# A change to a kernel

A Trainium2 kernel in raw Bass. Each change is traced through the code before it is run; then its result is given, and at the end why.

## The kernel

This version passes the check below. Parts that the changes do not touch are left out, as marked.

~~~python
from contextlib import ExitStack
import concourse.bass as bass
from concourse import mybir
F32 = mybir.dt.float32
BF16 = mybir.dt.bfloat16
ALU = mybir.AluOpType
ACT = mybir.ActivationFunctionType
AX = mybir.AxisListType
P = 128
LEVELS = 3
MAX_LEVELS = 2
BANK = 512
# ... lines 13 to 19 left out
HALF = 64
# ... lines 21 to 24 left out
class Batch:
    def __init__(self, c):
        self.c = c
    def __add__(self, n):
        return Batch(self.c + n)
    def times(self, f, extra=0):
        return f * self.c + extra
    def uses(self, f, extra=0, ring=2):
        return f * (self.c // ring) + extra
    @property
    def index(self):
        return self.c
    def slot(self, ring=2):
        return self.c % ring
# ... lines 39 to 41 left out
class Chain:
    def __init__(self, eng, sem):
        self.eng, self.sem, self.n = eng, sem, 0
# ... lines 45 to 52 left out
def flamingo_kernel(nc, x, ctx_in, mask, g_xattn, g_ffn, Wq, bq, Wk, bk, Wv, bv, W_gate, W_qkv, out):
    B, T, C = x.shape
    H = W_gate.shape[0]
    DX = T // H
    DF = C // H
    PT = C // P
    GROUPS = 4
    HP = H // 2
    NP = len(PAIRS)
    MAX_X = NP * (DX + 1)
    ROWS_X = MAX_X + MAX_LEVELS
    assert T == P and C == PT * P and ROWS_X <= HALF and NP * DF == MAX_ROW
    assert P // GROUPS >= 2 * DX + 2 and H == GROUPS * GROUPS
    XATTN_SCALE = float(DX) ** -0.5
    FFN_SCALE = float(DF) ** -0.5
    pairs = nc.dram_tensor("pairs", (B, 2, NP, DX, 2, HP, C), BF16).ap()
    aug_pairs = nc.dram_tensor("aug_pairs", (B, 2, NP, C), BF16).ap()
    qf_levels = nc.dram_tensor("qf_levels", (B, LEVELS, DF, H, T), BF16).ap()
    with ExitStack() as stack:
        def sb(name, shape, dt=F32):
            return stack.enter_context(nc.sbuf_tensor(name, shape, dt))
        def sem(name):
# ... lines 75 to 87 stand in the diff
        ident_bf = sb("ident_bf", [P, P], BF16)
        causal_bf = sb("causal_bf", [P, P], BF16)
        ones_row = sb("ones_row", [1, P])
        half_power = sb("half_power", [P, 1])
        first_head = sb("first_head", [P, H])
        w_rows = sb("w_rows", [P, 3, P])
        wqkv_rows = sb("wqkv_rows", [P, 3 * C // P, C])
        wgate_rows = sb("wgate_rows", [H, C])
        wT = sb("wT", [P, 3, P])
        bias_rows = sb("bias_rows", [1, 2, P])
        bias_perm = sb("bias_perm", [1, 2, P])
        bias_col = sb("bias_col", [P, 2])
        bv_all = sb("bv_all", [P, P])
        gates_in = sb("gates_in", [P, 2])
        gates = sb("gates", [P, 2])
        mask_rows = sb("mask_rows", [B * PT, P])
        mask_col = sb("mask_col", [P, B * PT])
        mask_gate = sb("mask_gate", [P, B * PT])
        mask_b = sb("mask_b", [B, C])
        aug_f = sb("aug_f", [B, 2, C])
        aug_r = sb("aug_r", [B, 2, C])
        aug_levels = sb("aug_levels", [B, 2, LEVELS, C], BF16)
        wfT = sb("wfT", [P, PT, 3 * C + H])
        xs = sb("xs", [P, B, C])
# ... lines 112 to 116 left out
        xn = sb("xn", [P, C])
# ... lines 118 to 121 left out
        v_sum = sb("v_sum", [P, PT, P])
# ... lines 123 to 126 left out
        neg_max = sb("neg_max", [P, 2, 2, HP * PT])
# ... lines 128 to 161 left out
        S = {}
        for name in (
            "weights_in bias_in gates_in bv_in maskrow_in mask_in qkv_in "
            "const_ready pool_chain dve_chain fill_ready ones_in causal_ready w_transposed w_copied "
            "wf_transposed wf_copied "
            "bias_ordered bias_mm bias_copied tanh_done aug_ready maskT_mm maskcol_ready aug_written vcols_zero vcols_ready "
            "norm_stats rstd_ready xn_ready qk_mm v_mm qk_copied v_added qk_masked qk_high qk_resid qk_mid qk_low v_ready "
            "scores_max max_taken max_split maxT_mm maxT_copied scores_exp exp_done pv_done pv_copied "
            "outT_mm attn_normed attnT_mm x_updated "
# ... lines 171 to 187 left out
        def schedule(cross_step, causal_step):
            for s in range(-4, B + 2):
                cross_step(Batch(s))
            for s in range(1, B + 1):
# ... lines 192 to 194 left out
        JOIN = B + 1
# ... lines 196 to 201 left out
        K_AHEAD = 6
        K_COL, G_COL, V_COL = C, 2 * C, 2 * C + H
        FFN_WEIGHTS = 4
        FROM_SP = 2
        def ffn_weights_due(s):
            return s.c - FFN_WEIGHTS if 0 <= s.c - FFN_WEIGHTS < 4 else None
        def live(b):
            return 0 <= b.c < B
# ... lines 210 to 216 left out
        def load_max(eng, b):
            if not live(b):
                return
            eng.wait_ge(S["maxT_copied"], b.times(1, 1))
            for par in range(2):
                first = par * HALF + MAX_X
                eng.dma_start(stacks[first:first + MAX_LEVELS, b.slot(RING), 0],
# ... lines 224 to 227 left out
        def _(sp):
# ... lines 229 to 247 left out
            for pair, level, n in K_RUNS:
                sp.dma_start(aug_pairs[:, 1, pair:pair + n], aug_levels[:, 1, level:level + 1].to_broadcast([B, n, C]))\
                    .then_inc(S["aug_written"], DMA)
            def load_inputs(b):
# ... lines 252 to 258 left out
                if b.c + 2 < B:
# ... lines 260 to 269 left out
            def load_stack(b):
# ... lines 271 to 276 left out
                for par in range(2):
                    first = par * HALF
                    sp.dma_start(stacks[first:first + NP * DX, b.slot(RING)].rearrange("p s h c -> p s (h c)"),
                                 pairs[b.index][:, :, :, par].rearrange("s n d h c -> (n d) s (h c)"))\
                        .then_inc(stack_in[b.slot(RING)], DMA)
                    first += NP * DX
                    for side in range(2):
                        sp.dma_start(stacks[first:first + NP, b.slot(RING), side],
# ... lines 285 to 343 left out
            for i in range(2):
                sp.wait_ge(levels_out[i], B // 2 * LEVEL_DMAS * DMA)
                sp.wait_ge(f_levels_out[i], B // 2 * PT * DMA)
            sp.wait_ge(S["aug_written"], 2 * LEVELS * DMA)
            sp.wait_ge(out_written, B * DMA)
        @block.gpsimd
        def _(pool):
# ... lines 351 to 357 left out
            def inverse_std(r, mv, ready, signal, b):
                pool.wait_ge(ready, b.times(1, 1))
                chain(nc.gpsimd.tensor_scalar(r, mv[:, 1:2], EPS, None, ALU.add))
                nc.gpsimd.tensor_tensor(r, r, half_power[:, :], ALU.pow).then_inc(signal, 1)
            def place_values(b):
                pool.wait_ge(S["v_added"], b.times(1, 1))
# ... lines 364 to 373 left out
                for t in range(PT):
                    for slot in range(2):
                        dst = v_cols[:, b.slot(V_RING), t, :, :].rearrange("p (r s j) x -> p r s j x", s=2, j=GROUPS)
                        src = v_sum[:, t, :].rearrange("p (r s j d) -> p r s j d", s=2, j=GROUPS, d=DX)
# ... lines 378 to 391 left out
            def cross_step(s):
# ... lines 393 to 396 left out
                for new in entering(s):
                    levels = qk_levels[:, new.slot()]
                    pool.wait_ge(S["qk_copied"], new.times(2, 2))
# ... lines 400 to 422 left out
            def causal_step(s):
# ... lines 424 to 443 left out
                if live(before):
                    pool.wait_ge(S["f_y_ready"], before.times(1, 1))
                    nc.gpsimd.tensor_tensor(xs[:, before.index, :], y_f[:, :], xs[:, before.index, :], ALU.add)\
# ... lines 447 to 449 left out
        def _(pe):
# ... lines 451 to 453 left out
            for n in range(3):
                last = nc.tensor.transpose(psum[:, BANK_A, n * P:(n + 1) * P], w_rows[:, n, :], ident[:, :])
            last.then_inc(S["w_transposed"], 1)
            pe.wait_ge(S["bias_ordered"], 2)
            for n in range(2):
                last = mm(psum[:, BANK_B, n:n + 1], bias_perm[0:1, n, :], ones_row[0:1, 0:1], start=True, stop=True)
            last.then_inc(S["bias_mm"], 1)
            pe.wait_ge(S["w_copied"], 3)
            def turn_mask():
                pe.wait_ge(S["maskrow_in"], DMA)
                nc.tensor.transpose(psum[:, bank_max[0], 0:B * PT], mask_rows[:, :], ident[0:B * PT, 0:B * PT])\
                    .then_inc(S["maskT_mm"], 1)
            def project_k(b, turned):
                if live(turned):
                    pe.wait_ge(S["maxT_copied"], turned.times(1, 1))
                pe.wait_ge(in_loaded[b.slot(RING)], b.uses(2 * DMA, 2 * DMA, RING))
                reached(pe, S["v_added"], b, 1)
                mm(psum[:, BANK_C, C:2 * C], wT[:, 1, :], ctx[:, b.slot(RING), :], start=True, stop=True)\
                    .then_inc(S["qk_mm"], 1)
            def project_q(b, turned):
                pe.wait_ge(S["xn_ready"], b.times(1, 1))
                if turned:
                    pe.wait_ge(S["maxT_copied"], turned.times(1, 1))
# ... lines 477 to 484 stand in the diff
                last.then_inc(S["v_mm"], 1)
            def max_free(b, h):
                if h == 0:
                    pe.wait_ge(stack_in[b.slot(RING)], b.uses(STACK_DMAS * DMA, STACK_DMAS * DMA, RING))
                reached(pe, S["max_taken"], b, H, h + 1 - len(bank_max))
            def max_scores(b, h, t):
                first = h % 2 * HALF
                last = mm(psum[:, bank_max[b.times(H, h) % len(bank_max)], t * C:(t + 1) * C],
                          stacks[first:first + MAX_X, b.slot(RING), 0, h // 2, t * P:(t + 1) * P],
# ... lines 494 to 504 stand in the diff
                                    max_levels[:, :, :, :].rearrange("p r l x -> p (r l x)"),
                                    ident_bf[:, :]).then_inc(S["maxT_mm"], 1)
            def exp_free(b, h):
                if h == 0:
                    if b.c == 0:
                        pe.wait_ge(S["ones_in"], 2 * DMA)
                    pe.wait_ge(max_in[b.slot()], b.uses(2 * DMA, 2 * DMA))
                reached(pe, S["exp_done"], b, H, h - 1)
            def exp_scores(b, h, t):
                first = h % 2 * HALF
                last = mm(psum[:, bank_exp[h % 2], t * C:(t + 1) * C],
                          stacks[first:first + ROWS_X, b.slot(RING), 1, h // 2, t * P:(t + 1) * P],
                          stacks[first:first + ROWS_X, b.slot(RING), 0, h // 2, :], start=True, stop=True)
                if t == PT - 1:
                    last.then_inc(S["scores_exp"], 1)
            def value_product(b, quad, t):
                region = quad // 2
                if t == 0:
                    pe.wait_ge(S["exp_done"], b.times(H, GROUPS * (quad + 1)))
                    if quad == 0:
                        pe.wait_ge(S["v_ready"], b.times(1, 1))
                        reached(pe, S["pv_copied"], b, 1)
                for j in range(GROUPS):
                    last = mm(psum[j * 32:(j + 1) * 32, BANK_PV, region * C:(region + 1) * C],
                              v_cols[:, b.slot(V_RING), t, GROUPS * quad + j, :],
                              probs[:, quad % 2, j, t * C:(t + 1) * C],
                              start=(quad % 2 == 0 and t == 0), stop=(quad % 2 == 1 and t == PT - 1),
                              skip_group_check=True)
                if t == PT - 1:
                    last.then_inc(S["pv_done"], 1)
# ... lines 535 to 540 stand in the diff
                        last = nc.tensor.transpose(psum[:, bank_outputs(b), n * P:(n + 1) * P],
                                                   pv_out[:, r * C + t * P:r * C + (t + 1) * P], ident[:, :])
# ... lines 543 to 548 stand in the diff
                    last = nc.tensor.transpose(psum[:, bank_back(b), t * P:(t + 1) * P], attn_t[:, t, :], ident[:, :])
                last.then_inc(S["attnT_mm"], 1)
            def turn_ffn_weights(s, part):
# ... lines 552 to 569 stand in the diff
                    b, e = lagged(s, h, LAG, H)
                    quad, j = divmod(e, GROUPS)
                    if live(nxt):
                        max_free(nxt, h)
                    if live(b):
                        exp_free(b, e)
                    for t in range(PT):
                        if live(nxt):
                            max_scores(nxt, h, t)
                        if live(b):
                            exp_scores(b, e, t)
                    if j % 2:
                        b, q = (b + -1, GROUPS - 1) if quad == 0 else (b, quad - 1)
                        if live(b):
# ... lines 584 to 615 stand in the diff
                        f_project_kg(Batch(0))
                    if at == (-2, 4):
                        f_turn_x(Batch(1))
                    if at == (-2, 7):
                        f_project_q(Batch(1))
                    if at == (-2, 11):
                        f_turn_k(Batch(0))
                    if at == (-2, 13):
                        f_project_kg(Batch(1))
                        f_project_v(Batch(1))
                    if at in ((-1, 1), (-1, 3), (-1, 5), (-1, 7)):
                        f_max_scores(Batch(0), h // 2)
                    if at == (-1, 6):
                        f_turn_x(Batch(2))
                    if at == (-1, 9):
                        f_project_q(Batch(2))
                    if at == (-1, 10):
                        f_turn_max(Batch(0))
                    if at == (-1, 11):
                        f_project_kg(Batch(2))
# ... lines 636 to 643 left out
            def bank_turn_x(b):
                return BANK_C if b.c == 0 else BANK_B
            def f_turn_x(b):
                pe.wait_ge(S["f_xn"], b.times(1, 1))
                if b.c == 0:
                    pe.wait_ge(S["maxT_copied"], B - 1)
# ... lines 650 to 652 left out
            def f_project_kg(b):
                reached(pe, S["f_k_selected"], b, 1)
                pe.wait_ge(S["f_xnT"], b.times(1, 1))
                for c in range(PT):
                    last = mm(psum[:, BANK_A, 0:C + H], xnT[:, c, :], wfT[:, c, K_COL:K_COL + C + H],
                              start=(c == 0), stop=(c == PT - 1))
                last.then_inc(S["f_kg_mm"], 1)
            def f_project_v(b):
                pe.wait_ge(S["f_q_copied"], b.times(1, 1))
                for c in range(PT):
                    last = mm(psum[:, BANK_C, C:2 * C], xnT[:, c, :], wfT[:, c, V_COL:V_COL + C],
                              start=(c == 0), stop=(c == PT - 1))
                last.then_inc(S["f_v_mm"], 1)
            def f_project_q(b):
                pe.wait_ge(S["f_xnT"], b.times(1, 1))
                reached(pe, S["f_v_selected"], b, 1)
                if b.c < 2:
                    pe.wait_ge(S["maxT_copied"], B - 1 + b.c)
                for t in range(PT):
                    for c in range(PT):
                        last = mm(psum[:, BANK_C, t * T:(t + 1) * T], wfT[:, c, t * P:(t + 1) * P], xnT[:, c, :],
# ... lines 674 to 681 left out
            def f_max_scores(b, n):
# ... lines 683 to 685 left out
                if n == (0 if b.c < 1 else 1):
                    reached(pe, S["f_maxT_copied"], b, 1)
                    if b.c == 1:
                        pe.wait_ge(S["x_updated"], B - 1)
# ... lines 690 to 711 left out
            def f_value_product(b):
                pe.wait_ge(S["f_masked"], b.times(4, 4))
                if b.c == 0:
                    pe.wait_ge(S["attn_normed"], B)
# ... lines 716 to 719 left out
            def f_turn_outputs(b):
                pe.wait_ge(S["f_pv_copied"], b.times(1, 1))
                for j in range(GROUPS):
                    last = nc.tensor.transpose(psum[:, BANK_B, j * P:(j + 1) * P], pvf_out[:, j * T:(j + 1) * T],
                                               ident[:, :])
                last.then_inc(S["f_outT_mm"], 1)
            def f_units(s):
                before, nxt, new = s + -1, s + 1, s + 3
                for n in range(4):
                    if live(s):
                        f_exp_scores(s, n)
                    if live(nxt):
                        f_max_scores(nxt, n)
                    if n == 0 and s.c == 0:
                        turn_outputs(Batch(B - 1))
                    if n == 2 and live(new):
                        f_turn_x(new)
            def f_after_units(s):
                before, nxt, nxt2, new = s + -1, s + 1, s + 2, s + 3
# ... lines 739 to 744 left out
                if live(nxt):
                    f_turn_max(nxt)
# ... lines 747 to 752 left out
                if live(new):
                    f_project_v(new)
            def causal_step(s):
                f_units(s)
                f_after_units(s)
            schedule(cross_step, causal_step)
        @block.scalar
        def _(act):
            def copy(dst, src, bias=0.0, scale=1.0, function=ACT.Copy):
                return nc.scalar.activation(dst, src, function, bias=bias, scale=scale)
            for n, w in enumerate((Wq, Wk, Wv)):
                act.dma_start(w_rows[:, n, :], w).then_inc(S["weights_in"], DMA)
            for n, v in enumerate((bq, bk)):
                act.dma_start(bias_rows[:, n, :], v.rearrange("(a n) -> a n", a=1)).then_inc(S["bias_in"], DMA)
            act.wait_ge(S["bias_in"], 2 * DMA)
            for n, scale in enumerate((XATTN_SCALE, 1.0)):
                copy(bias_perm[:, n, :].rearrange("a (d r h) -> a d r h", r=2, h=HP),
                     bias_rows[:, n, :].rearrange("a (h r d) -> a d r h", r=2, d=DX), scale=scale).then_inc(S["bias_ordered"], 1)
            act.wait_ge(S["bias_mm"], 1)
            for n in range(2):
# ... lines 773 to 778 stand in the diff
                        last = b + -1
                        act.wait_ge(max_in[last.slot()], last.uses(2 * DMA, 2 * DMA))
                    copy(max_rows[:, :], psum[0:MAX_LEVELS * H * PT, BANK_C, 0:P // 2].bitcast(BF16))\
                        .then_inc(S["maxT_copied"], 1)
                def copy_ffn_weights(part):
                    act.wait_ge(S["wf_transposed"], part + 1)
# ... lines 785 to 800 stand in the diff
                        act.wait_ge(S["bias_copied"], 2)
                    act.wait_ge(S["qk_mm"], b.times(2, 2 if b.c < K_AHEAD else 2 - n))
                    if n == 1:
                        reached(act, S["qk_masked"], b, 1)
                    copy(qk_raw[:, n, :], psum[:, BANK_C, n * C:(n + 1) * C], bias=bias_col[:, n:n + 1],
                         function=ACT.Identity).then_inc(S["qk_copied"], 1)
                for h in range(H):
                    b, e = lagged(s, h, LAG, H)
                    quad, j = divmod(e, GROUPS)
                    if h == 15 and live(before):
                        act.wait_ge(S["pv_done"], before.times(4, 4))
                        copy(pv_out[:, :], psum[:, BANK_PV, :]).then_inc(S["pv_copied"], 1)
                    if live(b):
                        act.wait_ge(S["scores_exp"], b.times(H, e + 1))
                        if j == 0:
# ... lines 816 to 833 stand in the diff
                                    last = new + -2
# ... lines 835 to 846 stand in the diff
                        write_k_levels(act, Batch(0))
                    if h == 7 and s.c == -4:
                        act.wait_ge(S["maskT_mm"], 1)
                        copy(mask_col[:, :], psum[:, bank_max[0], 0:B * PT]).then_inc(S["maskcol_ready"], 1)
                    if h == 15 and s.c == -3:
# ... lines 852 to 863 stand in the diff
                    if at == (-2, 5):
                        f_copy_x(Batch(1))
                    if at == (-2, 6):
                        f_weigh_heads(Batch(0))
                    if at == (-2, 8):
                        f_copy_q(Batch(1))
                        f_high_q(Batch(1))
                    if at == (-2, 12):
                        f_copy_k(Batch(0))
                        f_mid_q(Batch(1))
                    if at == (-2, 14):
                        f_copy_logit(Batch(1))
                    if at == (-1, 2):
                        f_weigh_heads(Batch(1))
                    if at == (-1, 7):
                        f_copy_x(Batch(2))
                    if at == (-1, 10):
                        f_copy_q(Batch(2))
                        f_copy_max(Batch(0))
                        f_high_q(Batch(2))
# ... lines 884 to 890 left out
            def f_weigh_heads(b):
                act.wait_ge(S["f_logit"], b.times(1, 1))
                nc.scalar.activation(gate_e[:, :], neg_logit[:, :], ACT.Exp, bias=top_neg[:, 0:1], scale=-1.0,
                                     accum_out=gate_sum[:, 0:1]).then_inc(S["f_gate_e"], 1)
            def f_copy_x(b):
                act.wait_ge(S["f_xnT_mm"], b.times(1, 1))
                copy(xnT[:, :, :], psum[:, BANK_C if b.c == 0 else BANK_B, 0:PT * T].rearrange("p (c t) -> p c t", c=PT))\
                    .then_inc(S["f_xnT"], 1)
            def f_copy_q(b):
                act.wait_ge(S["f_q_mm"], b.times(1, 1))
                reached(act, S["f_q_low"], b, 1)
                copy(qf_f[:, :], psum[:, BANK_C, 0:PT * T]).then_inc(S["f_q_copied"], 1)
            def f_copy_logit(b):
                act.wait_ge(S["f_kg_mm"], b.times(1, 1))
                copy(neg_logit[:, :], psum[:, BANK_A, C:C + H], scale=-1.0).then_inc(S["f_logit_in"], 1)
            def f_high_q(b):
# ... lines 907 to 910 left out
                copy(qf_lev[:, 0, :], qf_f[:, :]).then_inc(S["f_q_high"], 1)
            def f_mid_q(b):
                act.wait_ge(S["f_q_resid"], b.times(1, 1))
                copy(qf_lev[:, 1, :], qf_rest[:, :]).then_inc(S["f_q_mid"], 1)
            def f_copy_max(b):
# ... lines 916 to 919 left out
                copy(maxf_rows[:, :], psum[0:MAX_LEVELS * H, bank_max_f(b, 1), 0:P // 2].bitcast(BF16))\
                    .then_inc(S["f_maxT_copied"], 1)
            def f_copy_values(b):
                act.wait_ge(S["f_pv_done"], b.times(1, 1))
                copy(pvf_out[:, :], psum[:, BANK_PV, :]).then_inc(S["f_pv_copied"], 1)
            def f_copy_k(b):
                act.wait_ge(S["f_kT_mm"], b.times(1, 1))
                copy(kf_stack[:, b.slot(RING), :], psum[0:ROWS, bank_max_f(b, 0), 0:T // 2].bitcast(BF16))\
                    .then_inc(S["f_kT"], 1)
            def causal_step(s):
                before, nxt, nxt2, new = s + -1, s + 1, s + 2, s + 3
# ... lines 931 to 941 left out
                if live(nxt):
                    f_copy_max(nxt)
# ... lines 944 to 954 left out
        def _(dve):
# ... lines 956 to 958 left out
            def copy_weights():
                dve.wait_ge(S["w_transposed"], 1)
                v.tensor_scalar(wT[:, 0, :].rearrange("p (d r h) -> p h r d", r=2, h=HP),
                                psum[:, BANK_A, 0:P].rearrange("p (h r d) -> p h r d", r=2, h=HP),
                                XATTN_SCALE, None, ALU.mult).then_inc(S["w_copied"], 1)
                v.tensor_copy(wT[:, 1, :].rearrange("p (d r h) -> p h r d", r=2, h=HP),
                              psum[:, BANK_A, P:2 * P].rearrange("p (h r d) -> p h r d", r=2, h=HP)).then_inc(S["w_copied"], 1)
                v.tensor_copy(wT[:, 2, :], psum[:, BANK_A, 2 * P:3 * P]).then_inc(S["w_copied"], 1)
# ... lines 967 to 985 left out
            def normalise(b, dst, mv, r, signal):
                v.tensor_scalar(dst[:, :], xs[:, b.index, :], mv[:, 0:1], r, ALU.subtract, ALU.mult)\
                    .then_inc(signal, 1)
            def normalise_outputs(part, b, mark=None):
                rows = psum[:, bank_outputs(b), :].rearrange("p (g j x) -> p g j x", g=2 * PT, j=GROUPS)
                if part == 0:
                    dve.wait_ge(S["outT_mm"], b.times(1, 1))
                    return chain.mark(v.reciprocal(recip[:, :].rearrange("p (g j s) -> p g j s", g=2 * PT, j=GROUPS),
                                                   rows[:, :, :, 2 * DX:2 * DX + 2]))
                chain.passed(mark)
                if part == 1:
                    return chain.mark(v.tensor_tensor(
                        recip_g[:, :].rearrange("p (t n) -> p t n", t=PT), recip[:, :].rearrange("p (t n) -> p t n", t=PT),
                        mask_gate[:, bass.ds(b.times(PT), PT)].unsqueeze(2).to_broadcast([P, PT, 2 * 8]), ALU.mult))
                dst = attn_t[:, :, :].rearrange("p t (r s j d) -> p (t r) s j d", r=2, s=2, j=GROUPS)
                scale = recip_g[:, :].rearrange("p (g j s) -> p g j s", g=2 * PT, j=GROUPS)
                for slot in range(2):
                    last = v.tensor_tensor(dst[:, :, slot, :, :], rows[:, :, :, slot * DX:(slot + 1) * DX],
                                           scale[:, :, :, slot].unsqueeze(3).to_broadcast([P, 2 * PT, GROUPS, DX]),
                                           ALU.mult)
# ... lines 1006 to 1011 stand in the diff
                                     S["max_split"], mark)
                def moments_part(part, b, mark=None):
                    i = b.slot(RING)
                    if part == 0:
                        dve.wait_ge(x_loaded[b.slot(2 * RING)], b.uses(DMA, DMA, 2 * RING))
                    return moments(part, b, stats[:, i, :], meanvar[:, i, :], S["norm_stats"], mark)
                if live(s):
                    dve.wait_ge(S["max_taken"], s.times(H, H))
                    split = split_part(0, None)
                if s.c == -4:
                    moments_part(1, Batch(0), moments_part(0, Batch(0)))
                    copy_weights()
# ... lines 1024 to 1035 stand in the diff
                    if at == (-3, 2):
                        ramp[-3].normalise_new()
                    if at == (-3, 7):
                        ramp[-3].moments_next()
                    if at == (-2, 1):
                        ramp[-2].normalise_new()
                    if at == (-2, 4):
                        ramp[-2].rank_heads()
                        ramp[-2].first_maxima()
                    if at == (-2, 6):
                        ramp[-2].maxima()
                    if at == (-2, 7):
                        ramp[-2].values()
                    if at == (-1, 0):
                        ramp[-1].enter()
                    if at == (-1, 2):
                        ramp[-1].first_maxima()
                    if at == (-1, 6):
                        ramp[-1].maxima()
                    if at == (-1, 10):
                        ramp[-1].values()
                    if at == (0, 0):
                        ramp[0].enter()
                    if at == (0, 2):
                        ramp[0].first_maxima()
                    if at == (0, 6):
                        ramp[0].maxima()
                    if at == (0, 10):
                        ramp[0].values()
                    if h in (12, 13) and s.c > -4:
# ... lines 1066 to 1076 stand in the diff
                            reached(dve, S["v_ready"], new, 1)
                            v.tensor_tensor(v_sum[:, :, :],
                                            psum[:, BANK_C, 0:PT * P].rearrange("p (t o) -> p t o", t=PT),
                                            bv_all[:, :].unsqueeze(1).to_broadcast([P, PT, P]), ALU.add)\
                                .then_inc(S["v_added"], 1)
                    if h == 3 and s.c == -4:
                        split_mask()
                        for b in moments_due(s):
                            moments_part(1, b, moments_part(0, b))
                    if h == 15 and s.c == -3:
                        v.memset(v_cols[:, 1], 0.0).then_inc(S["vcols_zero"], 1)
                    if h == 5 and s.c == -2:
                        for n in range(2, V_RING):
                            v.memset(v_cols[:, n], 0.0).then_inc(S["vcols_zero"], 1)
                    if h == 15 and s.c == -2:
                        v.memset(one_rows[:, :], 1.0).then_inc(S["fill_ready"], 1)
                    if h == 4 and s.c == -1:
# ... lines 1094 to 1105 stand in the diff
            def lay_out_k(part, mark):
                k_rows = kf_rows[:, 0:MAX_ROW].rearrange("p (g d) -> p g d", d=DF)
                kk = kv_one[:, 0, :].unsqueeze(1)
                chain.passed(mark)
                if part == 0:
                    return chain.mark(v.tensor_copy(k_rows[:, 0:3, :], kk.to_broadcast([P, 3, DF])))
                if part == 1:
                    return chain.mark(v.tensor_tensor(kf_rest[:, :, :], kk.to_broadcast([P, 2, DF]), k_rows[:, 0:2, :],
                                                      ALU.subtract))
                if part == 2:
                    return chain.mark(v.tensor_copy(k_rows[:, 3:5, :], kf_rest[:, :, :]))
                v.tensor_tensor(k_rows[:, 5, :], kf_rest[:, 0, :], k_rows[:, 3, :], ALU.subtract).then_inc(S["f_kT_in"], 1)
            def finish(part, b, mark=None):
                rows = psum[:, BANK_B, :].rearrange("p (j g x) -> p j g x", j=GROUPS, g=GROUPS)
                if part == 0:
                    dve.wait_ge(S["f_outT_mm"], b.times(1, 1))
                    return chain.mark(v.reciprocal(recip_f[:, :].rearrange("p (j g) -> p j g", j=GROUPS), rows[:, :, :, DF]))
                reached(dve, S["f_out_ready"], b, 1)
                chain.passed(mark)
                v.tensor_tensor(y_f[:, :].rearrange("p (g j d) -> p j g d", g=GROUPS, j=GROUPS), rows[:, :, :, 0:DF],
                                recip_f[:, :].rearrange("p (j g) -> p j g", j=GROUPS).unsqueeze(3)
                                .to_broadcast([P, GROUPS, GROUPS, DF]), ALU.mult).then_inc(S["f_y_ready"], 1)
            class Causal:
                def __init__(self, s):
                    self.before, self.nxt, self.nxt2, self.new, self.new2 = s + -1, s + 1, s + 2, s + 3, s + 4
                    self.head = self.recip = self.gate = self.value = None
                def reduce_max(self, n):
                    nxt = self.nxt
                    if live(nxt):
                        dve.wait_ge(S["f_scores_max"], nxt.times(4, n + 1))
                        v.tensor_reduce(out=neg_max_f[:, n * GROUPS:(n + 1) * GROUPS],
                                        in_=psum[:, bank_max_f(nxt, n), :]
                                        .rearrange("p (h t) -> p h t", h=GROUPS), op=ALU.max, axis=AX.X, negate=True)\
                            .then_inc(S["f_max_taken"], 1)
                def split_part(self, part, mark=None):
                    if live(self.nxt):
# ... lines 1142 to 1157 left out
                def top_logit(self):
                    nxt2 = self.nxt2
                    if live(nxt2):
                        dve.wait_ge(S["f_logit_in"], nxt2.times(1, 1))
                        v.tensor_reduce(out=top_neg[:, 0:1], in_=neg_logit[:, :], op=ALU.min, axis=AX.X)\
                            .then_inc(S["f_logit"], 1)
                def rank_top(self):
                    nxt2 = self.nxt2
                    if live(nxt2):
# ... lines 1167 to 1170 left out
                        self.head = chain.mark(v.tensor_reduce(out=rank_top[:, :], in_=rank[:, :], op=ALU.max, axis=AX.X))
# ... lines 1172 to 1179 left out
                def choose_value(self):
                    nxt2 = self.nxt2
                    if live(nxt2):
                        dve.wait_ge(S["f_v_mm"], nxt2.times(1, 1))
                        if nxt2.c == 0:
                            dve.wait_ge(S["maxT_copied"], B)
                        self.choose(1, psum[:, BANK_C, C:2 * C], S["f_v_selected"])
                def choose_key(self):
                    nxt2 = self.nxt2
                    if live(nxt2):
                        dve.wait_ge(S["f_kg_mm"], nxt2.times(1, 1))
                        self.choose(0, psum[:, BANK_A, 0:C], S["f_k_selected"])
                    if live(self.before):
                        self.recip = finish(0, self.before)
                    if live(nxt2):
                        dve.wait_ge(S["f_k_selected"], nxt2.times(1, 1))
                        kv = chain.mark(v.tensor_reduce(out=kv_one[:, 0, :], in_=kv_sel[:, 0], op=ALU.add, axis=AX.X))
# ... lines 1197 to 1199 left out
                def sum_values(self):
                    nxt2 = self.nxt2
                    if live(nxt2):
                        dve.wait_ge(S["f_v_selected"], nxt2.times(1, 1))
                        self.value = chain.mark(v.tensor_reduce(out=kv_one[:, 1, :], in_=kv_sel[:, 1], op=ALU.add, axis=AX.X))
# ... lines 1205 to 1217 left out
                def maxima(self):
                    nxt, nxt2 = self.nxt, self.nxt2
# ... lines 1220 to 1223 left out
                    if live(nxt):
                        dve.wait_ge(S["f_max_taken"], nxt.times(4, 4))
# ... lines 1226 to 1230 left out
                def values(self):
# ... lines 1232 to 1236 left out
            def causal_step(s):
# ... lines 1238 to 1240 left out
                step.maxima()
                step.values()
# ... lines 1243 to 1262 left out
~~~

## The check

Each version is built for the chip and then run in the instruction-level simulator with its race detector on. The run must end, and the outputs must be finite and agree with the reference within bounds. A version can fail by a data race, a semaphore race, a deadlock, NaN or inf, wrong values, a read of memory that it has not written, or a refusal by the build. The simulator fills memory that was never written with NaN and refuses most reads of bytes that still belong to an earlier tile.

## Change 1, to the kernel above

~~~diff
--- before.py
+++ after.py
@@ -75,13 +75,33 @@
             return stack.enter_context(nc.semaphore(name))
         psum = stack.enter_context(nc.psum_tensor("psum", [P, 8, BANK], F32))
         BANK_PV, BANK_A, BANK_B, BANK_C = 4, 5, 6, 7
-        bank_max = [0, BANK_A, BANK_B]
+        bank_max = [0, 1, BANK_A, BANK_B]
         BANK_D = 1
+        JOINED = B - 3
+        class Slots:
+            def __init__(self, s):
+                late = s.c - 2 >= JOINED
+                alone = s.c < 0
+                self.outputs = 1 if late else 2
+                self.scale = (3, 5) if late else (2, 2)
+                self.back = 7 if late else 10
+                self.add = 9 if late else 10
+                self.maxima = 3 if late or s.c < 2 else 5
+                self.xn = 3 if alone else 6
+                self.q = 5 if alone else 8
+                self.values = 9 if alone else 12
+                self.v_sum = 11 if alone else 14
+                self.high = 9 if alone else 10
+                self.mid = 12 if alone else 13
         def bank_max_f(b, n):
             return BANK_D if b.c >= 1 and n % 2 else 0
         def bank_outputs(b):
+            if b.c < JOINED:
+                return BANK_C
             return BANK_PV if b.c == B - 1 else BANK_D
         def bank_back(b):
+            if b.c < JOINED:
+                return BANK_C
             return BANK_B if b.c == B - 1 else BANK_D
         bank_exp = [2, 3]
         ident = sb("ident", [P, P])
@@ -477,8 +497,10 @@
                 if b.c >= K_AHEAD:
                     pe.wait_ge(S["qk_copied"], b.times(2, 1))
                 mm(psum[:, BANK_C, 0:C], wT[:, 0, :], xn[:, :], start=True, stop=True).then_inc(S["qk_mm"], 1)
-            def project_v(b):
+            def project_v(b, out_b):
                 pe.wait_ge(S["qk_copied"], b.times(2, 2))
+                if live(out_b):
+                    pe.wait_ge(S["x_updated"], out_b.times(1, 1))
                 for t in range(PT):
                     last = mm(psum[:, BANK_C, t * P:(t + 1) * P], ctx[:, b.slot(RING), t * P:(t + 1) * P], wT[:, 2, :],
                               start=True, stop=True)
@@ -494,11 +516,17 @@
                           stacks[first:first + MAX_X, b.slot(RING), 1, h // 2, :], start=True, stop=True)
                 if t == PT - 1:
                     last.then_inc(S["scores_max"], 1)
+            def bank_c_free(s):
+                pe.wait_ge(S["v_added"], min(s.c + 4, B))
+                if K_AHEAD <= s.c + 4 < B:
+                    pe.wait_ge(S["qk_copied"], 2 * (s.c + 4) + 1)
+                if ffn_weights_due(s + -1) is not None:
+                    pe.wait_ge(S["wf_copied"], min(PT * (ffn_weights_due(s + -1) + 1), 3 * PT + 1))
             def turn_max(b):
                 pe.wait_ge(S["max_split"], b.times(1, 1))
-                pe.wait_ge(S["v_added"], min(b.c + 4, B))
-                if K_AHEAD <= b.c + 4 < B:
-                    pe.wait_ge(S["qk_copied"], 2 * (b.c + 4) + 1)
+                bank_c_free(b)
+                if live(b + -2) and bank_outputs(b + -2) == BANK_C:
+                    pe.wait_ge(S["attn_normed"], b.times(1, -1))
                 if b.c == B - 1:
                     pe.wait_ge(S["f_q_copied"], 1)
                 nc.tensor.transpose(psum[0:MAX_LEVELS * H * PT, BANK_C, 0:P // 2].bitcast(BF16),
@@ -535,6 +563,10 @@
             def turn_outputs(b):
                 reached(pe, S["x_updated"], b, 1)
                 pe.wait_ge(S["pv_copied"], b.times(1, 1))
+                if bank_outputs(b) == BANK_C:
+                    bank_c_free(b + 2)
+                if bank_outputs(b) == BANK_D:
+                    pe.wait_ge(S["max_taken"], H * B)
                 for t in range(PT):
                     for r in range(2):
                         n = t * 2 + r
@@ -543,6 +575,9 @@
                 last.then_inc(S["outT_mm"], 1)
             def turn_back(b):
                 pe.wait_ge(S["attn_normed"], b.times(1, 1))
+                if bank_back(b) == BANK_C:
+                    pe.wait_ge(S["maxT_copied"], b.times(1, 3))
+                    pe.wait_ge(S["qk_copied"], 2 * min(b.c + 3 + 4, B))
                 if b.c == B - 1:
                     pe.wait_ge(S["f_xnT"], 4)
                 for t in range(PT):
@@ -552,18 +587,20 @@
                 if part == 0:
                     pe.wait_ge(S["qkv_in"], 2 * DMA)
                 pe.wait_ge(S["x_updated"], s.c - 1)
+                pe.wait_ge(S["v_added"], s.c + 5)
                 if part < 3:
                     for c in range(PT):
                         for t in range(PT):
-                            last = nc.tensor.transpose(psum[:, BANK_D, c * C + t * P:c * C + (t + 1) * P],
+                            last = nc.tensor.transpose(psum[:, BANK_C, c * C + t * P:c * C + (t + 1) * P],
                                                        wqkv_rows[:, part * PT + t, c * P:(c + 1) * P], ident[:, :])
                 else:
                     for c in range(PT):
-                        last = nc.tensor.transpose(psum[:, BANK_D, c * H:(c + 1) * H],
+                        last = nc.tensor.transpose(psum[:, BANK_C, c * H:(c + 1) * H],
                                                    wgate_rows[:, c * P:(c + 1) * P], ident[0:H, 0:H])
                 last.then_inc(S["wf_transposed"], 1)
             def cross_step(s):
                 out_b, nxt = s + -2, s + 1
+                slots = Slots(s)
                 if s.c == -1:
                     pe.wait_ge(S["maskcol_ready"], 1)
                 for h in range(H):
@@ -584,32 +621,33 @@
                             value_product(b, q, j // 2)
                     if place(s, h) == (-2, 3):
                         f_project_v(Batch(0))
-                    if h == 3 and live(s):
+                    if h == 0 and K_AHEAD <= s.c + 4 < B:
+                        if ffn_weights_due(s + -1) is not None:
+                            pe.wait_ge(S["wf_copied"], min(PT * (ffn_weights_due(s + -1) + 1), 3 * PT + 1))
+                        project_k(s + 4, Batch(-1))
+                    if h == slots.maxima and live(s):
                         turn_max(s)
-                    if h == 11 and ffn_weights_due(s) is not None:
+                    if h == 14 and ffn_weights_due(s) is not None:
                         turn_ffn_weights(s, ffn_weights_due(s))
                     for new in entering(s):
-                        if h == 5:
+                        if h == slots.q:
                             if new.c < K_AHEAD:
                                 project_k(new, s)
                             project_q(new, s if live(s) else None)
-                        if h == 9:
-                            project_v(new)
-                    if h == H - 1 and K_AHEAD <= s.c + 5 < B:
-                        project_k(s + 5, Batch(-1))
+                        if h == slots.values:
+                            project_v(new, out_b)
                     if h == 7 and s.c == -4:
                         turn_mask()
-                    if h == 1 and live(out_b) and out_b.c < B - 1:
-                        if ffn_weights_due(s + -1) is not None:
-                            pe.wait_ge(S["wf_copied"], min(PT * (ffn_weights_due(s + -1) + 1), 3 * PT + 1))
+                    if h == slots.outputs and live(out_b) and out_b.c < B - 1:
                         turn_outputs(out_b)
-                    if h == 7 and live(out_b):
+                    if h == slots.back and live(out_b):
                         turn_back(out_b)
                     at = place(s, h)
-                    if at == (-3, 6):
+                    if at == (-3, 12):
                         pe.wait_ge(S["causal_ready"], 1)
+                        pe.wait_ge(S["x_updated"], JOINED)
                         f_turn_x(Batch(0))
-                    if at == (-3, 9):
+                    if at == (-3, 14):
                         f_project_q(Batch(0))
                     if at == (-2, 2):
                         pe.wait_ge(S["max_taken"], H * B)
@@ -773,6 +811,7 @@
                 copy(bias_col[:, n:n + 1], psum[:, BANK_B, n:n + 1]).then_inc(S["bias_copied"], 1)
             def cross_step(s):
                 before = s + -1
+                slots = Slots(s)
                 def copy_max(b):
                     act.wait_ge(S["maxT_mm"], b.times(1, 1))
                     if b.c >= 1:
@@ -785,16 +824,16 @@
                     if part == 0:
                         for c in range(PT):
                             copy(wfT[:, c, 0:C].rearrange("p (d h) -> p h d", h=H),
-                                 psum[:, BANK_D, c * C:(c + 1) * C].rearrange("p (h d) -> p h d", h=H),
+                                 psum[:, BANK_C, c * C:(c + 1) * C].rearrange("p (h d) -> p h d", h=H),
                                  scale=FFN_SCALE).then_inc(S["wf_copied"], 1)
                     elif part < 3:
                         first = K_COL if part == 1 else V_COL
                         for c in range(PT):
                             copy(wfT[:, c, first:first + C].rearrange("p (d h) -> p h d", h=H),
-                                 psum[:, BANK_D, c * C:(c + 1) * C].rearrange("p (h d) -> p h d", h=H))\
+                                 psum[:, BANK_C, c * C:(c + 1) * C].rearrange("p (h d) -> p h d", h=H))\
                                 .then_inc(S["wf_copied"], 1)
                     else:
-                        copy(wfT[:, :, G_COL:G_COL + H], psum[:, BANK_D, 0:PT * H].rearrange("p (c h) -> p c h", c=PT))\
+                        copy(wfT[:, :, G_COL:G_COL + H], psum[:, BANK_C, 0:PT * H].rearrange("p (c h) -> p c h", c=PT))\
                             .then_inc(S["wf_copied"], 1)
                 def copy_projection(b, n):
                     if b.c == 0 and n == 1:
@@ -816,18 +855,18 @@
                             reached(act, S["pv_done"], b, 4, quad - 1)
                         nc.scalar.activation(probs[:, quad % 2, j, :], psum[:, bank_exp[e % 2], :], ACT.Exp)\
                             .then_inc(S["exp_done"], 1)
-                    if h == 3 and live(s):
+                    if h == slots.maxima and live(s):
                         copy_max(s)
                         if s.c < FROM_SP:
                             load_max(act, s)
-                    if h == 13 and ffn_weights_due(s) is not None:
+                    if h == 15 and ffn_weights_due(s) is not None:
                         copy_ffn_weights(ffn_weights_due(s))
                     for new in entering(s):
-                        if h == 5:
+                        if h == slots.q:
                             if new.c < K_AHEAD:
                                 copy_projection(new, 1)
                             copy_projection(new, 0)
-                        n = h - 9
+                        n = h - slots.high
                         if n in (0, 1):
                             if n == 0:
                                 if new.c >= 2:
@@ -835,12 +874,12 @@
                                     act.wait_ge(levels_out[last.slot()], last.uses(LEVEL_DMAS * DMA, LEVEL_DMAS * DMA))
                                 act.wait_ge(S["qk_masked"], new.times(1, 1))
                             copy(qk_levels[:, new.slot(), n, 0, :], qk_f[:, n, :]).then_inc(S["qk_high"], 1)
-                        n = h - 12
+                        n = h - slots.mid
                         if n in (0, 1):
                             if n == 0:
                                 act.wait_ge(S["qk_resid"], new.times(1, 1))
                             copy(qk_levels[:, new.slot(), n, 1, :], qk_rest[:, n, :]).then_inc(S["qk_mid"], 1)
-                    if h == 0 and K_AHEAD <= s.c + 4 < B:
+                    if h == 1 and K_AHEAD <= s.c + 4 < B:
                         copy_projection(s + 4, 1)
                     if h == 7 and s.c == -3:
                         act.wait_ge(S["qk_low"], 1)
@@ -852,12 +891,12 @@
                         act.wait_ge(S["gates_in"], 2 * DMA)
                         nc.scalar.activation(gates[:, :], gates_in[:, :], ACT.Tanh).then_inc(S["tanh_done"], 1)
                     at = place(s, h)
-                    if at == (-3, 7):
+                    if at == (-3, 13):
                         f_copy_x(Batch(0))
-                    if at == (-3, 10):
+                    if at == (-3, 15):
                         f_copy_q(Batch(0))
                         f_high_q(Batch(0))
-                    if at == (-3, 13):
+                    if at == (-2, 1):
                         f_mid_q(Batch(0))
                     if at == (-2, 2):
                         f_copy_logit(Batch(0))
@@ -1006,6 +1045,7 @@
                 last.then_inc(S["attn_normed"], 1)
             def cross_step(s):
                 out_b, nxt = s + -2, s + 1
+                slots = Slots(s)
                 split = stat = norm = None
                 def split_part(part, mark):
                     return split_max(part, neg_max[:, s.slot()], [max_levels[:, :, l, :] for l in range(MAX_LEVELS)],
@@ -1024,12 +1064,12 @@
                 if live(s):
                     split_part(1, split)
                 for h in range(H):
-                    if live(nxt):
+                    if h % 2 and live(nxt):
+                        first = bank_max[nxt.times(H, h - 1) % len(bank_max)]
                         dve.wait_ge(S["scores_max"], nxt.times(H, h + 1))
-                        v.tensor_reduce(out=neg_max[:, nxt.slot(), h % 2, h // 2 * PT:(h // 2 + 1) * PT],
-                                        in_=psum[:, bank_max[nxt.times(H, h) % len(bank_max)], :]
-                                        .rearrange("p (t c) -> p t c", t=PT), op=ALU.max, axis=AX.X, negate=True)\
-                            .then_inc(S["max_taken"], 1)
+                        v.tensor_reduce(out=neg_max[:, nxt.slot(), :, h // 2 * PT:(h // 2 + 1) * PT],
+                                        in_=psum[:, first:first + 2, :].rearrange("p n (t c) -> p n t c", t=PT),
+                                        op=ALU.max, axis=AX.X, negate=True).then_inc(S["max_taken"], 2)
                     at = place(s, h)
                     if at == (-4, 12):
                         ramp[-4].moments_next()
@@ -1066,11 +1106,11 @@
                         for b in moments_due(s):
                             stat = moments_part(h - 12, b, stat)
                     for new in entering(s):
-                        if h == 3:
+                        if h == slots.xn:
                             dve.wait_ge(S["rstd_ready"], new.times(1, 1))
                             reached(dve, S["qk_mm"], new, 2)
                             normalise(new, xn, meanvar[:, new.slot(RING), :], rstd[:, new.slot(RING), :], S["xn_ready"])
-                        if h == 11:
+                        if h == slots.v_sum:
                             if new.c == 0:
                                 dve.wait_ge(S["bv_in"], DMA)
                             dve.wait_ge(S["v_mm"], new.times(1, 1))
@@ -1094,12 +1134,12 @@
                         dve.wait_ge(S["maskcol_ready"], 1)
                         dve.wait_ge(S["tanh_done"], 1)
                         v.tensor_scalar(mask_gate[:, :], mask_col[:, :], gates[:, 0:1], None, ALU.mult)
-                    if h == 3 and live(out_b):
+                    if h == slots.scale[0] and live(out_b):
                         norm = normalise_outputs(0, out_b)
                         norm = normalise_outputs(1, out_b, norm)
-                    if h == 5 and live(out_b):
+                    if h == slots.scale[1] and live(out_b):
                         normalise_outputs(2, out_b, norm)
-                    if h == 9 and live(out_b):
+                    if h == slots.add and live(out_b):
                         dve.wait_ge(S["attnT_mm"], out_b.times(1, 1))
                         v.tensor_tensor(xs[:, out_b.index, :], psum[:, bank_back(out_b), 0:C], xs[:, out_b.index, :], ALU.add)\
                             .then_inc(S["x_updated"], 1)
~~~

### Trace

1. Hunks in order.
- Header: `bank_max` goes from 3 to 4 banks (0, 1, 5, 6). `JOINED` and `Slots` are new. `bank_outputs` and `bank_back` give BANK_C (7) for b < B-3.
- PE: `project_v` gains an `x_updated` wait. `bank_c_free` is new. `turn_max`, `turn_outputs` and `turn_back` gain waits. `turn_ffn_weights` moves from bank 1 to bank 7. The schedule in h moves, and `project_k(s+4)` goes to h=0.
- ACT: weight copies read bank 7, and slots move. `f_copy_x`, `f_copy_q` and `f_mid_q` move to later slots.
- DVE: one reduce covers two heads and adds 2 to `max_taken`. The output stages move.

2. Paired reduce. At h=1 `first = bank_max[(16*nxt+0) % 4]` is 0, so banks 0:2. At h=3 the index is 2, so banks 5:7, which are A and B. Both pairs are adjacent. The input is [P,2,PT,C] and the output `neg_max[:, slot, :, ...]` is [P,2,PT]; the n axis is h%2, matching the old parity index. `assert H == GROUPS*GROUPS` makes H 16, even. The Trainium skill's advanced page says one instruction may read several PSUM banks. The operand is legal.

3. Do the reuse waits hold with steps of 2? `max_free` asks for 16b+h-3, taking `reached` by its evident meaning. For h=0 that is 16b-3; the counter takes even values, so 16b-2, meaning heads 12 and 13 of the previous batch are taken. Head 12 held bank 0: correct. For h=1, 16b-2 frees bank 1. For h=2, 16b-1 needs 16b, heads 14 and 15, banks 5 and 6. No bank is released early, and PE can issue a pair before DVE needs it. The total is 16B, so `H * B` waits are met.

4. Other users of these banks. Bias and weight setup in banks 5 and 6 precedes batch 0: PE waits `w_copied` 3, and `qk_copied` follows ACT's `bias_copied` wait. Bank 0's mask copy is followed by `maskcol_ready` at s=-1. Bank 1 outputs remain for B-3 and B-2, where `pe.wait_ge(S["max_taken"], H * B)` closes the overlap. The weights leave bank 1 altogether.

5. Bank 7 in a middle step (s >= 2, new = s+4 as the constants imply):
- h0: `project_k` writes the upper half after `v_added` s+4, and after `wf_copied` when weights came the step before.
- h1: ACT copies K, so `qk_copied` becomes 2(s+4)+1.
- h2: `turn_outputs(s-2)` waits `bank_c_free(s)`: `v_added` s+4 and that same count, plus `x_updated` s-2.
- h2: DVE scales, giving `attn_normed` s-1.
- h5: `turn_max(s)` waits `b.times(1, -1)` = s-1, exactly the batch s-2 scaling.
- h8: `project_q` waits `maxT_copied` s+1.
- h10: `turn_back` waits `maxT_copied` b+3 = s+1 and `qk_copied` 2(s+5), so Q is read.
- h12: `project_v` waits `x_updated` out_b+1 = s-1, after DVE's add.
- h14: `turn_ffn_weights` waits `v_added` s+5, after DVE's sum.
Every handover of the bank is waited for.

6. Once nothing enters, does `turn_outputs(s-2)` still know that `copy_max(s-1)` is over? At s=B-3, step B-4 has no `project_q`, but `turn_back` at h10 of that step waited `maxT_copied` B-3. PE is in order, so the read is over. For s=2, step 1 still has `project_q`.

7. Does any wait form a cycle? PE h2 needs ACT h1, which needs PE h0 and the preceding masking. DVE h6 `xn_ready` precedes PE h8; its `qk_mm` wait of 2*new is met by the previous Q, because K comes before Q for each batch. PE h10 needs ACT h5 and h8 and DVE h2. PE h12 needs DVE h10, which needs PE h10. PE h14 needs DVE h14, which needs PE h12 and, for the reduce at h13, PE h13. ACT h15 needs PE h14. All point backwards.

8. `turn_ffn_weights` has `s.c + 5` without `min`. Parts run at s=4..7, so the largest wait is 12. Is B at least 12? B is not printed. The printed `f_project_kg(Batch(0))` at place -2 (s=B-1 by `JOIN = B + 1`) needs the gate columns copied at s=7, so B exceeds 8. A power of two such as 16 satisfies 12; 10 would hang. `wf_copied` for part 3 is min(4PT, 3PT+1) = 7 with PT=2, which is reached.

9. First trips. For s<0 the slots are 3, 5, 9, 11, 9 and 12, the old order. For s=0 and 1 `maxima` is 3; no output is live. K for new < 6 is issued beside Q, for new = 4 and 5 after `maxT_copied`.

10. Join. At s=B-2, `f_turn_x(Batch(0))` moves to h12 in bank 7. It waits `x_updated` B-3, which is the add of batch B-4 at h10, and `maxT_copied` B-1. `f_project_q` at h14 waits `f_xnT`, so ACT's read is over. At s=B-1, `f_project_v(0)` waits `f_q_copied`; `turn_max(B-1)` at h3 does too, and `turn_outputs(B-3)` at h1 already waited `x_updated` B-3. `f_project_q(1)` waits `maxT_copied` B. No overlap is left.

11. `exp_free` waits `max_in` at h = LAG, and `turn_max` now sits at h5. LAG is left out. ACT copies the last product at h=15, and that product comes at LAG+3, which suits a LAG well above 5 but does not prove it. SP's and the pool's order around the later `v_mm` and `f_q_resid` is also left out.

12. `pv_out`: ACT's rewrite at h15 waits `pv_done` of a product issued after `turn_outputs` at h2, so PE order protects the read. `attn_t` is rewritten after the previous add, which waited `attnT_mm`.

13. Weighing. No printed line fails. The riskiest new access is `turn_outputs` into bank 7 at h2, closed by `bank_c_free(b + 2)` with the `x_updated` wait. What remains is a hang through an unseen LAG, an unseen SP order or a small B. A pass is the forecast.

Verdict before the run: it passes the check (chance of passing: 80 in 100).

### Result

The version passed the check. It also gave the right result on a Trainium2 chip.

## Why change 1 passed

A near version failed with a data race:

~~~text
PsumBankConflict: PSUM bank conflict (core 0): PE WRITE(psum) and the earlier Activation READ(psum) both use PSUM bank 7, partitions 0-31, and nothing orders them: the earlier instruction is Activation instruction #90 and engine PE is only synchronized with Activation instructions through #89.
Prior Instruction I-5104 : ACT Activation wait:S[qk_mm]>=14 out=[dt.float32@qk_raw_set:[[512, 128], [1, 256]]] in=[dt.float32@psum_set+3584:[[4096, 128], [1, 256]], dt.float32@bias_col_set:[[2, 128], [1, 1]], 1, 0] func=ActivationFunctionType.Identity  update:S[qk_copied]++1
[cut]
~~~

From that version to this one:

~~~diff
--- before.py
+++ after.py
@@ -578,5 +578,5 @@
                 if bank_back(b) == BANK_C:
                     pe.wait_ge(S["maxT_copied"], b.times(1, 3))
-                    pe.wait_ge(S["qk_copied"], 2 * min(b.c + 3 + 3, B))
+                    pe.wait_ge(S["qk_copied"], 2 * min(b.c + 3 + 4, B))
                 if b.c == B - 1:
                     pe.wait_ge(S["f_xnT"], 4)
~~~

The version moves the early batches' output and back transposes and the FFN weight transposes into PSUM bank 7, which the projections and the transposed maxima already used, so that bank passes between PE, ACT and DVE many times per step. The handover that the near version breaks is `turn_back`. At h=10 PE writes columns from 0 of bank 7, while ACT's Q copy from h=8 may still read them.

The line that holds is `pe.wait_ge(S["qk_copied"], 2 * min(b.c + 3 + 4, B))`. With s = b+2 the batch entering is s+4 = b+6. Each batch adds two to `qk_copied`, so its K and Q copies are both done at 2(b+7).

The near version had `b.c + 3 + 3`, one batch short. Its message names the pair's reader: an ACT copy that waits `S[qk_mm]>=14`, from `psum_set+3584`, which is 7*512, column 0. By `copy_projection` that is the Q copy of batch 6. For b=0 the near wait was 12; the Q copy brings the count to 14. The printed part of the message does not name the PE instruction, but the one line that differs is a wait in `turn_back`, and batch 6 = b+6 gives b=0.

The rule comes from the message and agrees with the Trainium skill's PSUM page: two engines must not touch one bank and quadrant unordered.

The trace in hindsight. The forecast was right. Step 5 decided it: "h10: `turn_back` waits `maxT_copied` b+3 = s+1 and `qk_copied` 2(s+5), so Q is read" is exactly the wait that the near version had one batch short. Step 13 named `turn_outputs` as the riskiest access; the near run shows `turn_back` as a place that did break, which step 5 had already closed. The pass settles the doubts in steps 8 and 11 for the shapes run: B is large enough for `s.c + 5` to reach 12, and neither the unseen `LAG` nor the SP and pool order hangs or races. Step 5's new = s+4 and steps 11 and 12 rested partly on left-out lines.

To carry over. When a change moves more work into a PSUM bank shared by several engines, recount each wait against the last reader before it, in batches ahead, since one batch short lets PE overwrite columns that a copy is still reading.
